# A change to a kernel

A Trainium2 kernel in raw Bass. Each change is traced through the code before it is run; then its result is given, and at the end why.

## The inputs

From the reference program:

~~~python
kernel_name = 'mk_decoder_postln_d2_seqx_r4_c2bcc1'
~~~

The reference program's inputs, by name, type and shape:

~~~text
x: float32 [2, 1024, 256]
ctx_768: float32 [2, 64, 192]
mask_1x1xSxS2_bk0: bool [1, 1, 1024, 64]
L0_attn_Wq: float32 [256, 256]
L0_attn_Wk: float32 [256, 256]
L0_attn_Wv: float32 [256, 256]
L0_attn_Wo: float32 [256, 256]
L0_attn_bo: float32 [256]
L0_xattn_W_d2v: float32 [256, 192]
L0_xattn_b_d2v: float32 [256]
L0_xattn_W_img: float32 [256, 256]
L0_xattn_b_img: float32 [256]
L0_xattn_W_txt: float32 [256, 256]
L0_xattn_b_txt: float32 [256]
L0_xattn_W_att0: float32 [128, 256]
L0_xattn_b_att0: float32 [128]
L0_xattn_W_att1: float32 [128, 256]
L0_xattn_b_att1: float32 [128]
L0_xattn_W_f1: float32 [1024, 512]
L0_xattn_b_f1: float32 [1024]
L0_xattn_W_f2: float32 [256, 1024]
L0_xattn_b_f2: float32 [256]
L0_ffn_router_W: float32 [256, 8]
L0_ffn_router_b: float32 [8]
L0_ffn_W1: float32 [8, 256, 1024]
L0_ffn_b1: float32 [8, 1024]
L0_ffn_W2: float32 [8, 1024, 256]
L0_ffn_b2: float32 [8, 256]
L1_attn_W_Q: float32 [256, 256]
L1_attn_W_K: float32 [256, 256]
L1_attn_W_V: float32 [256, 256]
L1_xattn_ln_gamma: float32 [256]
L1_xattn_ln_beta: float32 [256]
L1_xattn_Wq: float32 [256, 1024]
L1_xattn_Wkv: float32 [192, 2048]
L1_xattn_Wo: float32 [1024, 256]
L1_xattn_bo: float32 [256]
L1_ffn_w1_w: float32 [1024, 256]
L1_ffn_w1_s: float32 [1024]
L1_ffn_w2_w: float32 [1024, 256]
L1_ffn_w2_s: float32 [1024]
L1_ffn_h1_w: float32 [1024, 1024]
L1_ffn_h1_s: float32 [1024]
L1_ffn_h2_w: float32 [1024, 1024]
L1_ffn_h2_s: float32 [1024]
L1_ffn_w3_w: float32 [256, 1024]
L1_ffn_w3_s: float32 [256]
~~~

## The kernel

This version passes the check below. Parts that the changes do not touch are left out, as marked.

~~~python
from contextlib import ExitStack
# ... lines 2 to 7 stand in the diff
ALU = mybir.AluOpType
ACT = mybir.ActivationFunctionType
AX = mybir.AxisListType
RMAX = bass.bass_isa.ReduceOp.max
P = 128
B, S, D = 2, 1024, 256
N = B * S
NT = N // P
TB = S // P
KD = D // P
H, DH = 16, 16
SC, DC = 64, 192
FF = 1024
KF = FF // P
NE = 8
NS = 24
# ... lines 24 to 31 left out
class Chain:
    def __init__(self, nc, eng, sem):
        self.eng, self.sem, self.base, self.done = eng, sem, 0, 0
    def __call__(self, ins):
        self.behind(ins, 0)
    def behind(self, ins, later):
        ins.then_inc(self.sem, 1)
        self.done += 1
        self.eng.wait_ge(self.sem, self.base + self.done - later)
    def enter(self, i, per):
        self.before = self.base + self.done
        self.base, self.done, self.per = i * per + self.before, 0, per
    def leave(self, trips):
        assert self.done == self.per, f"the body has {self.done} links, not {self.per}"
        self.base, self.done = self.before + trips * self.per, 0
class Space:
    def __init__(self, nc, at, end):
        self.nc, self.at, self.end = nc, at, end
    def __call__(self, name, shape, dt):
        size = 1
        for n in shape[1:]:
            size *= n
        size *= mybir.dt.size(dt)
        t = self.nc.alloc_sbuf_tensor_at(name, shape, dt, offset=self.at)
        self.at += -(-size // 64) * 64
        assert self.at <= self.end, (name, self.at, self.end)
        return t
class Names:
    pass
def spread(ap, axis, n):
    ap = ap.unsqueeze(axis)
    shape = list(ap.shape)
    shape[axis] = n
    return ap.broadcast_to(shape)
def setup(nc, ctx, m, base):
    s = Space(nc, base, base + 212800)
    m.x = s("x_tok", [P, NT, D], F32)
    big = s.at
    m.big = big
    s.at += 131072
    m.w1e = Space(nc, big, big + 65536)("w1e", [P, NE, KD, FF], F32)
    m.w2e = Space(nc, big + 65536, big + 131072)("w2e", [P, NE, KF, D], F32)
# ... lines 74 to 82 stand in the diff
    m.s3 = s("s3", [P, D], F32)
    m.rb = s("rb", [P, NE], F32)
    m.rw = s("rw", [P, KD, NE], F32)
    m.gb = s("gb", [P, 2, KD], F32)
    m.sc1 = s("sc1", [P, 4, KF], F32)
# ... lines 88 to 94 stand in the diff
    m.hmax = s("hmax", [P, 2, KF, 2], F32)
    m.col = s("col", [P, 16], F32)
    m.bcol = s("bcol", [P, 16], F32)
    m.biasf = s("biasf", [P, 2, KF], F32)
    m.biasq = s("biasq", [P, 2, KF], F32)
    m.avg = s("avg", [P, KD, B], F32)
# ... lines 101 to 106 stand in the diff
    m.bf2 = s("bf2", [P, D], F32)
    m.kvT = s("kvT", [P, 2, B * SC], F32)
    m.kv = s("kv", [SC, 2, B, P], F32)
    m.zero = s("zero", [P, D], F32)
    m.work = s.at
# ... lines 112 to 123 left out
    m.xT = r("xT", [P, KD, N], F32)
    m.scr_b = r.at
def constants(nc, m, g, link):
    link(nc.gpsimd.memset(m.ident[:, :], 0.0))
    link(nc.gpsimd.affine_select(out=m.ident[:, :], in_=m.ident[:, :], compare_op=ALU.not_equal, fill=1.0,
                                 base=0, pattern=[[-1, P]], channel_multiplier=1))
    link(nc.gpsimd.tensor_copy(m.identb[:, :], m.ident[:, :]))
    nc.gpsimd.memset(m.ones[:, :], 1.0).then_inc(m.ones_ready, 1)
    link(nc.gpsimd.memset(m.onesb[:, :], 1.0))
    link(nc.gpsimd.affine_select(out=m.before[:, :], in_=m.onesb[:, :], compare_op=ALU.is_gt, fill=0.0,
                                 base=0, pattern=[[1, P]], channel_multiplier=-1))
# ... lines 135 to 137 left out
    link(nc.gpsimd.affine_select(out=m.tri[:, :, :], in_=m.tri[:, :, :], compare_op=ALU.is_ge, fill=0.0,
                                 base=0, pattern=[[1, H], [-1, H]], channel_multiplier=0))
    link(nc.gpsimd.memset(m.mhalf[:, :], -0.5))
    link(nc.gpsimd.memset(m.rep[:, :], 1.0))
def stage_bits(nc, m, ins):
    sem = m.sem
# ... lines 144 to 171 left out
    with nc.Block() as block:
# ... lines 173 to 188 left out
        def _(act):
# ... lines 190 to 194 left out
            act.dma_start(m.sc1[:, :, :], ins["sc1"]).then_inc(small_loaded, 16)
# ... lines 196 to 199 left out
        def _(g):
# ... lines 201 to 214 left out
            for n in range(3):
                g.wait_ge(col_ready, n + 1)
                nc.gpsimd.partition_all_reduce(m.col[:, 2 * n + 1:2 * n + 2], m.col[:, 2 * n:2 * n + 1],
                                               P, RMAX).then_inc(col_reduced, 1)
        @block.tensor
        def _(pe):
            pe.wait_ge(ones_ready := m.ones_ready, 1)
            pe.wait_ge(sums_ready, 1)
            nc.tensor.matmul(ps_sum[:, 0:8], m.ones[:, :], sums[:, :], start=True, stop=True).then_inc(sums_total, 1)
# ... lines 224 to 314 left out
def moments(nc, v, link, stats, src):
    link(nc.vector.bn_stats(stats[:, 0:6], src))
    v.sem_inc(link.sem, 1)
# ... lines 318 to 322 left out
    for lo in range(step, H, step):
# ... lines 324 to 328 left out
def stage_attn0(nc, m, ins):
    sem = m.sem
# ... lines 331 to 339 left out
    vs = [s(f"a_v{u}", [P, H, H], F32) for u in range(2)]
# ... lines 341 to 351 left out
    stats = [s(f"a_stats{u}", [P, 16], F32) for u in range(2)]
# ... lines 353 to 359 left out
    def first(t):
        return isinstance(t, int) and t == 0
    def last_step(t):
        return isinstance(t, int) and t == NT - 1
    with nc.Block() as block:
        @block.sync
        def _(sp):
            for u in range(2):
                sp.dma_start(xin[u][:, :, :], ins["xT"][u, :, :, :]).then_inc(xT_loaded[u], 16)
# ... lines 369 to 375 left out
        def _(g):
            def normed(t, u):
                g.wait_ge(var_ready, t + 1)
                power(nc, m, stats[u]).then_inc(pow_done, 1)
                g.wait_ge(x1_ready, t + 1)
                nc.gpsimd.tensor_tensor(m.x[:, bass.ds(t, 1), :], x1[u][:, :].unsqueeze(1),
                                        m.bf2[:, :].unsqueeze(1), ALU.add)
# ... lines 383 to 386 left out
        def _(pe):
# ... lines 388 to 394 left out
            def outputs(t, u):
                pe.wait_ge(attn_ready, t + 1)
                for k in range(KD):
                    last = nc.tensor.transpose(bank_t[u][:, k * P:(k + 1) * P],
                                               attn[:, :, :].rearrange("p a b -> p (a b)")[:, k * P:(k + 1) * P],
                                               m.ident[:, :])
                last.then_inc(attn_turned, 1)
                if not first(t):
                    pe.wait_ge(x1T_copied, t)
                pe.wait_ge(attnT_ready, t + 1)
                for k in range(KD):
                    last = nc.tensor.matmul(bank_o[u][:, 0:D], attnT[u][:, k, :], m.wo0[:, k, :],
                                            start=(k == 0), stop=(k == KD - 1))
                last.then_inc(out_done, 1)
# ... lines 409 to 429 left out
        def _(act):
            def prepared(t, u):
                act.wait_ge(qkv_done, t + 1)
                nc.scalar.activation(vs[u][:, :, :].rearrange("p a b -> p (a b)"), bank_v[u][:, 0:D],
                                     ACT.Copy).then_inc(v_copied, 1)
                act.wait_ge(pre_ready, t + 1)
                nc.scalar.activation(qk[u][:, :, :], qk[u][:, :, :], ACT.Exp).then_inc(exp_done, 1)
            def attn_copied(t, u):
                act.wait_ge(attn_turned, t + 1)
                nc.scalar.activation(attnT[u][:, :, :].rearrange("p k n -> p (k n)"), bank_t[u][:, 0:D],
                                     ACT.Copy).then_inc(attnT_ready, 1)
            def x1_copied(t, u):
                act.wait_ge(x1_turned, t + 1)
                nc.scalar.activation(m.xT[:, :, bass.ds(t * P, P)],
                                     bank_o[u][:, D:2 * D].rearrange("p (k n) -> p k n", k=KD),
                                     ACT.Copy).then_inc(x1T_copied, 1)
# ... lines 446 to 451 left out
            act.sem_inc(x1T_copied, 1)
# ... lines 453 to 456 left out
        def _(v):
# ... lines 458 to 468 left out
            def weights(t, u):
# ... lines 470 to 485 left out
                def part(lo, n):
# ... lines 487 to 490 left out
            def weighted(t, u):
                v.wait_ge(v_copied, t + 1)
                def part(lo, n):
# ... lines 494 to 500 left out
                v.sem_inc(attn_ready, 1)
            def summed(t, u):
                v.wait_ge(out_done, t + 1)
                link(V.tensor_tensor(r[:, :].unsqueeze(1), bank_o[u][:, 0:D].unsqueeze(1),
                                     m.x[:, bass.ds(t, 1), :], ALU.add))
                moments(nc, v, link, stats[u], r[:, :])
                V.tensor_scalar(stats[u][:, 8:9], stats[u][:, 7:8], LN_EPS, None, ALU.add).then_inc(var_ready, 1)
            def normalised(t, u):
                v.wait_ge(pow_done, t + 1)
                V.tensor_scalar(x1[u][:, :], r[:, :], stats[u][:, 6:7], stats[u][:, 9:10],
                                ALU.subtract, ALU.mult).then_inc(x1_ready, 1)
# ... lines 512 to 535 left out
def stage_mix(nc, m, ins):
    sem = m.sem
# ... lines 538 to 555 left out
    with nc.Block() as block:
        @block.gpsimd
        def _(g):
            g.wait_ge(amax_ready, 1)
            nc.gpsimd.partition_all_reduce(col[:, 1:2], col[:, 0:1], P, RMAX).then_inc(amax_reduced, 1)
# ... lines 561 to 594 left out
        def _(act):
            with act.Fori(0, JN) as j:
                for l in range(2):
                    for b in range(B):
                        act.wait_ge(sub_ready[b], j * 2 + l + 1)
                        nc.scalar.activation(pr[b][:, :, :], pr[b][:, :, :], ACT.Exp,
                                             scale=1.0 / 16.0).then_inc(exp_done[b], 1)
# ... lines 602 to 661 left out
def stage_bitffn(nc, m, ins):
    sem = m.sem
# ... lines 664 to 670 left out
    at = s("f_at", [P, KD, B], F32)
# ... lines 672 to 674 left out
    with nc.Block() as block:
        @block.gpsimd
        def _(g):
# ... lines 678 to 680 left out
            nc.gpsimd.partition_all_reduce(col[:, 5:6], col[:, 4:5], P, RMAX).then_inc(hmax_reduced, 1)
# ... lines 682 to 700 left out
        def _(v):
# ... lines 702 to 718 left out
            v.sem_inc(h_read, 4)
# ... lines 720 to 759 left out
    stats = [s(f"f_stats{u}", [P, 16], F32) for u in range(2)]
    NG = KF // 2
    def tile(j, b, u):
        return bass.ds(2 * j + b * TB + u, 1)
    with nc.Block() as block:
        @block.tensor
        def _(pe):
            def hidden(j, b, n):
                for f in range(KF):
                    if f % 2 == 0 and not (isinstance(n, int) and n == 0):
                        pe.wait_ge(g_read, (n - 1) * NG + f // 2 + 1)
                    for k in range(KD):
                        last = nc.tensor.matmul(m.banks[f // 2][:, f % 2 * BLK2:(f % 2 + 1) * BLK2],
                                                m.q["f1"][:, k, f * P:(f + 1) * P],
                                                m.qx[:, k, bass.ds(j * BLK2 + b * S, BLK2)],
                                                start=(k == 0), stop=(k == KD - 1))
                    if f % 2:
                        last.then_inc(g_done, 1)
            def turned(n):
                for u in range(2):
                    pe.wait_ge(x2_ready[u], n + 1)
                    for k in range(KD):
                        last = nc.tensor.transpose(m.banks[6 + u][:, k * P:(k + 1) * P],
                                                   x2[u][:, k * P:(k + 1) * P], m.ident[:, :])
                    last.then_inc(x2_turned[u], 1)
            def outputs(b, n):
                pe.wait_ge(qh_ready, n + 1)
                for u in range(2):
                    for k in range(KF):
                        last = nc.tensor.matmul(m.banks[4 + u][:, 0:D], qh[b][:, k, u * P:(u + 1) * P],
                                                m.q["f2"][:, k, :], start=(k == 0), stop=(k == KF - 1))
                    last.then_inc(o_done[u], 1)
# ... lines 792 to 818 left out
        def _(act):
            def hidden(b, n):
                for f in range(KF):
                    if f % 2 == 0:
                        act.wait_ge(g_done, n * NG + f // 2 + 1)
                    last = nc.scalar.activation(ht[b][:, f, :], m.banks[f // 2][:, f % 2 * BLK2:(f % 2 + 1) * BLK2],
                                                ACT.Relu, bias=m.biasq[:, b, f:f + 1], scale=m.rep[:, 0:1])
                    if f % 2:
                        last.then_inc(g_read, 1)
            def copied(n):
                for u in range(2):
                    act.wait_ge(x2_turned[u], n + 1)
                    nc.scalar.activation(x2T[u][:, :, :].rearrange("p k n -> p (k n)"), m.banks[6 + u][:, 0:D],
                                         ACT.Copy).then_inc(x2T_ready[u], 1)
# ... lines 833 to 843 left out
        def _(g):
            with g.Fori(0, J2) as j:
                for b in range(B):
                    for u in range(2):
                        g.wait_ge(var_ready[u], j * B + b + 1)
                        power(nc, m, stats[u]).then_inc(pow_done[u], 1)
# ... lines 850 to 853 left out
        def _(v):
# ... lines 855 to 862 left out
            def summed(j, b, n):
                for u in range(2):
                    v.wait_ge(o_done[u], n + 1)
                    link(nc.vector.scalar_tensor_tensor(r[u][:, :].unsqueeze(1), m.banks[4 + u][:, 0:D].unsqueeze(1),
                                                        m.rep[:, 1:2], m.x[:, tile(j, b, u), :], ALU.mult, ALU.add))
                    moments(nc, v, link, stats[u], r[u][:, :])
                    nc.vector.tensor_scalar(stats[u][:, 8:9], stats[u][:, 7:8], LN_EPS, None,
                                            ALU.add).then_inc(var_ready[u], 1)
            def logits(j, b, n):
# ... lines 872 to 875 left out
            def normalised(n):
                for u in range(2):
                    v.wait_ge(pow_done[u], n + 1)
                    nc.vector.tensor_scalar(x2[u][:, :], r[u][:, :], stats[u][:, 6:7], stats[u][:, 9:10],
                                            ALU.subtract, ALU.mult).then_inc(x2_ready[u], 1)
# ... lines 881 to 903 left out
def stage_route(nc, m, ins):
    sem = m.sem
# ... lines 906 to 925 left out
    with nc.Block() as block:
# ... lines 927 to 930 left out
        def _(g):
# ... lines 932 to 938 left out
            nc.gpsimd.tensor_copy(iota_s[:, :], iota_i[:, NE + NT:NE + NT + NS]).then_inc(iota_ready, 1)
# ... lines 940 to 955 left out
        def _(v):
# ... lines 957 to 960 left out
            V.tensor_tensor(d[:, :, :], m.logits[:, :, :], spread(t16[:, 0, :], 2, NE),
                            ALU.subtract).then_inc(diff_ready, 1)
# ... lines 963 to 993 left out
            V.tensor_copy(m.slot[:, :], t16[:, 3, :]).then_inc(slot_ready, 1)
def stage_experts(nc, m, ins):
    sem = m.sem
# ... lines 997 to 1022 left out
    with nc.Block() as block:
        @block.sync
        def _(sp):
            sp.wait_ge(m.scattered, 16 * NT)
            sp.sem_inc(xs_turned, 2)
            sp.sem_inc(y_ready, 2)
            def rows(n, u):
                sp.wait_ge(xs_turned, n + 1)
                sp.dma_start(xs[u][:, :], m.xs[bass.ds(n * P, P), :]).then_inc(xs_loaded[u], 16)
# ... lines 1032 to 1052 left out
        def _(g):
            g.sem_inc(y_free, 2)
            with g.Fori(0, TRIPS) as i:
                for u in range(2):
                    g.wait_ge(y_ready, 2 * i + u + 3)
                    g.dma_start(m.ys[bass.ds((2 * i + u) * P, P), :], y[u][:, :]).then_inc(y_stored[u], 16)
                for u in range(2):
                    g.wait_ge(y_stored[u], i * 16 + 16)
                    g.sem_inc(y_free, 1)
        @block.tensor
        def _(pe):
# ... lines 1064 to 1068 left out
            def hidden(n, u, e):
                pe.wait_ge(xsT_ready, n + 1)
                for c in range(2):
                    for k in range(KD):
                        last = nc.tensor.matmul(bank_h[u][c][:, :], xsT[u][:, k, :],
                                                m.w1e[:, bass.ds(e, 1), k, c * 512:(c + 1) * 512],
                                                start=(k == 0), stop=(k == KD - 1))
                last.then_inc(h_done, 1)
# ... lines 1077 to 1134 left out
        def _(v):
# ... lines 1136 to 1144 left out
            with v.Fori(0, TRIPS - 1) as i:
                for u in range(2):
                    rows_copied(2 * i + u + 1, 1 - u)
                    output(2 * i + u, u)
# ... lines 1149 to 1162 stand in the diff
    m.wqkv1 = s("wqkv1", [P, KD, 3 * D], F32)
# ... lines 1164 to 1182 stand in the diff
             "probT", "out_done", "out_var", "out_pow", "x5", "x5_turned", "x5_copied", "x5T_copied",
             "y_done", "y_read", "y_var", "y_pow", "y_ready", "y_stored", "y_free")
# ... lines 1185 to 1190 stand in the diff
    xn = x3
    stats = both("stats", [P, 16])
# ... lines 1193 to 1215 stand in the diff
    with nc.Block() as block:
# ... lines 1217 to 1227 stand in the diff
                    sp.dma_start(out[bass.ds(j * P + b * S, P), :], y[b][:, :]).then_inc(q["y_stored"][b], 16)
                for b in range(B):
                    sp.wait_ge(q["y_stored"][b], j * 16 + 16)
                    sp.sem_inc(q["y_free"][b], 1)
        @block.gpsimd
        def _(g):
            def powers(i, name, st):
# ... lines 1235 to 1272 stand in the diff
                pe.wait_ge(m.raws_loaded, 16 * 6)
                for n in range(2):
                    for f in range(KF):
                        c = f % 4 * P
                        for k, rows in ((0, P), (1, DC - P)):
                            last = nc.tensor.matmul(G[2 * n + f // 4][:, c:c + P],
                                                    wkv[0:rows, k, n * FF + f * P:n * FF + (f + 1) * P],
# ... lines 1280 to 1294 left out
            def folded_outputs():
                for b in range(B):
                    for c in range(4):
                        n = 4 + b * 4 + c
                        pe.wait_ge(fold_read, n - 1)
                        for h in range(4 * c, 4 * c + 4):
                            rows = slice(h % 2 * D2, (h % 2 + 1) * D2)
                            lo = h // 2 % 2 * D
# ... lines 1303 to 1307 left out
            def turned(a, src, name, done):
                for b in range(B):
                    pe.wait_ge(q[name][b], a + 1)
                    for k in range(KD):
                        last = nc.tensor.transpose(O[b][:, D + k * P:D + (k + 1) * P],
                                                   src[b][:, k * P:(k + 1) * P], m.ident[:, :])
                    last.then_inc(q[done][b], 1)
            def qkv(a, b):
                pe.wait_ge(q["x3T"][b], a + 1)
                for lo, hi, to in ((0, 2 * D, A[b][0]), (2 * D, 3 * D, A[b][1])):
                    for k in range(KD):
                        last = nc.tensor.matmul(to[:, 0:hi - lo], xT[b][:, k, :], m.wqkv1[:, k, lo:hi],
                                                start=(k == 0), stop=(k == KD - 1))
                last.then_inc(q["qkv_done"][b], 1)
            def scores(a, b):
                pe.wait_ge(q["xnT"][b], a + 1)
                for n in range(2):
                    nc.tensor.matmul(A[b][n][:, :], m.identb[:, :],
                                     m.maskb[:, bass.ds(a, 1), :].broadcast_to([P, 8, SC]),
                                     start=True, stop=False)
                    for k in range(KD):
                        last = nc.tensor.matmul(A[b][n][:, :], xT[b][:, k, :],
                                                m.M[:, b, k, n * 512:(n + 1) * 512],
                                                start=False, stop=(k == KD - 1))
                last.then_inc(q["score_done"][b], 1)
            def turned_probs(a, b):
                pe.wait_ge(q["prob"][b], a + 1)
                for k in range(KF):
                    last = nc.tensor.transpose(A[b][k // 4][:, k % 4 * P:(k % 4 + 1) * P],
                                               pr[b][:, k * P:(k + 1) * P], m.ident[:, :])
                last.then_inc(q["prob_turned"][b], 1)
            def summed(a, b):
                pe.wait_ge(q["probT"][b], a + 1)
                for k in range(KF):
# ... lines 1342 to 1380 stand in the diff
            for b in range(B):
                qkv(0, b)
            folded_queries()
            folded_outputs()
            turned(0, xn, "xn", "xn_turned")
            for b in range(B):
                scores(0, b)
            for b in range(B):
# ... lines 1389 to 1424 stand in the diff
                for b in range(B):
                    act.wait_ge(q["x3_turned"][b], a + 1)
                    nc.scalar.activation(xT[b][:, :, :].rearrange("p k n -> p (k n)"), O[b][:, D:2 * D],
                                         ACT.Copy).then_inc(q["x3T"][b], 1)
            def v_and_exp(a, b):
                act.wait_ge(q["qkv_done"][b], a + 1)
                nc.scalar.activation(vs[b][:, :, :].rearrange("p a b -> p (a b)"), A[b][1][:, 0:D],
                                     ACT.Copy).then_inc(q["v_copied"][b], 1)
                act.wait_ge(q["pre"][b], a + 1)
                nc.scalar.activation(qk[b], qk[b], ACT.Exp).then_inc(q["exp"][b], 1)
            def xn_copied(a):
                for b in range(B):
                    act.wait_ge(q["xn_turned"][b], a + 1)
# ... lines 1438 to 1445 left out
            def probs_copied(a, b):
# ... lines 1447 to 1449 left out
                for n in range(2):
                    last = nc.scalar.activation(pT[:, 4 * n:4 * n + 4, :].rearrange("p k n -> p (k n)"),
                                                A[b][n][:, :], ACT.Copy)
                last.then_inc(q["probT"][b], 1)
# ... lines 1454 to 1473 stand in the diff
                    for c in range(2):
                        last = nc.scalar.activation(t[:, 4 * c:4 * c + 4, :].rearrange("p f c -> p (f c)"),
                                                    G[2 * n + c][:, :], ACT.Copy)
# ... lines 1477 to 1505 left out
            for b in range(B):
                score_exp(0, b)
# ... lines 1508 to 1513 stand in the diff
                x3_copied(a)
                first(j, 5, 6)
                v_and_exp(a, 0)
                v_and_exp(a, 1)
                first(j, 6, KF)
                hidden(j, 0, 0, KF)
# ... lines 1520 to 1534 left out
        def _(v):
            link = m.vlink
            link.eng = v
            V = nc.vector
            def variance(stats, src, done):
                moments(nc, v, link, stats, src)
                V.tensor_scalar(stats[:, 8:9], stats[:, 7:8], LN_EPS, None, ALU.add).then_inc(done, 1)
# ... lines 1542 to 1557 stand in the diff
                    link(V.tensor_reduce(mx[b][:, 0, :], g32, AX.X, ALU.max))
                    V.tensor_tensor(qk[b].rearrange("p (g n) -> p g n", n=16), g32, spread(mx[b][:, 0, :], 2, 16),
                                    ALU.subtract).then_inc(q["pre"][b], 1)
                for b in range(B):
# ... lines 1562 to 1568 left out
                    def part(lo):
# ... lines 1570 to 1585 left out
                for b in range(B):
                    normed(b, a, xn[b][:, :], x4[b][:, :], "x4_pow").then_inc(q["xn"][b], 1)
# ... lines 1588 to 1604 left out
                for b in range(B):
                    v.wait_ge(q["out_done"][b], a + 1)
                    link(V.tensor_tensor(r[b][:, :], O[b][:, 0:D], x4[b][:, :], ALU.add))
                    variance(stats[b], r[b][:, :], q["out_var"][b])
# ... lines 1609 to 1619 stand in the diff
                                         ALU.add))
                    variance(ystats[b], y[b][:, :], q["y_var"][b])
                for b in range(B):
                    v.wait_ge(q["y_pow"][b], j + 1)
                    V.tensor_scalar(y[b][:, :], y[b][:, :], ystats[b][:, 6:7], ystats[b][:, 9:10], ALU.subtract,
                                    ALU.mult).then_inc(q["y_ready"][b], 1)
            for b in range(B):
# ... lines 1627 to 1641 stand in the diff
        m = Names()
        setup(nc, ctx, m, SBUF_BASE)
        m.xs = nc.dram_tensor("expert_rows", (NS * P, D), F32, kind="Internal").ap()
        m.ys = nc.dram_tensor("expert_out", (NS * P, D), F32, kind="Internal").ap()
        for stage in STAGES:
            own = []
            def sem(name):
                own.append(nc.alloc_semaphore(name))
                return own[-1]
# ... lines 1651 to 1654 left out
        m.sem = m.keep
# ... lines 1656 to 1716 left out
    ins = {name[3:]: nc.dram_tensor(name, a.shape, mybir.dt.from_np(a.dtype), kind="ExternalInput").ap()
           for name, a in arrays.items()}
# ... lines 1719 to 1722 left out
~~~

## The check

Each version is built for the chip and then run in the instruction-level simulator with its race detector on. The run must end, and the outputs must be finite and agree with the reference within bounds. A version can fail by a data race, a semaphore race, a deadlock, NaN or inf, wrong values, a read of memory that it has not written, or a refusal by the build. The simulator fills memory that was never written with NaN and refuses most reads of bytes that still belong to an earlier tile.

## Change 1, to the kernel above

~~~diff
--- before.py
+++ after.py
@@ -2,6 +2,7 @@
 import concourse.bass as bass
 from concourse import mybir
 F32 = mybir.dt.float32
+F32R = mybir.dt.float32r
 BF16 = mybir.dt.bfloat16
 U8 = mybir.dt.uint8
 U32 = mybir.dt.uint32
@@ -74,9 +75,6 @@
     m.scr = big + 131072 - 32768
     m.ident = s("ident", [P, P], F32)
     m.identb = s("identb", [P, P], BF16)
-    m.ones = s("ones", [P, P], F32)
-    m.onesb = s("onesb", [P, P], BF16)
-    m.before = s("before", [P, P], BF16)
     m.mhalf = s("mhalf", [P, 1], F32)
     m.maskb = s("maskb", [P, TB, SC], BF16)
     m.bo1 = s("bo1", [P, D], F32)
@@ -88,7 +86,6 @@
     m.slot = s("slot", [P, NT], U32)
     m.gate = s("gate", [P, NT], F32)
     m.te = s("te", [P, NS], U32)
-    m.logits = s("logits", [P, NT, NE], F32)
     m.wscale = s("wscale", [P, 8], F32)
     m.amax = s("amax", [P, NT], F32)
     m.amaxf = s("amaxf", [P, 8], F32)
@@ -101,6 +98,10 @@
     m.avgq = s("avgq", [P, KD, B], BF16)
     m.rep = s("rep", [P, 2], F32)
     m.late_work = s.at
+    m.ones = s("ones", [P, P], F32)
+    m.onesb = s("onesb", [P, P], BF16)
+    m.before = s("before", [P, P], BF16)
+    m.logits = s("logits", [P, NT, NE], F32)
     m.seg = s("seg", [P, H, H], F32)
     m.tri = s("tri", [P, H, H], F32)
     m.bo0 = s("bo0", [P, D], F32)
@@ -1149,14 +1150,18 @@
             rows_copied(NS - 1, 1)
             output(NS - 2, 0)
             output(NS - 1, 1)
+def two_names(s, name, shape):
+    at = s.at
+    whole = s(name, shape, F32)
+    return whole, s.nc.alloc_sbuf_tensor_at(name + "_reduced", shape, F32R, offset=at)
 def late_map(nc, m):
     s = Space(nc, m.big, m.big + 131072)
-    m.w1 = s("ffn_w1", [P, KD, FF], F32)
-    m.w2 = s("ffn_w2", [P, KD, FF], F32)
-    m.wh1 = s("ffn_h1", [P, KF, FF], F32)
+    m.w1 = two_names(s, "ffn_w1", [P, KD, FF])
+    m.w2 = two_names(s, "ffn_w2", [P, KD, FF])
+    m.wh1 = two_names(s, "ffn_h1", [P, KF, FF])
     m.late = s.at
-    m.wh2 = s("ffn_h2", [P, KF, FF], F32)
-    m.w3 = s("ffn_w3", [P, KF, D], F32)
+    m.wh2 = two_names(s, "ffn_h2", [P, KF, FF])
+    m.w3 = two_names(s, "ffn_w3", [P, KF, D])
     m.cross = s.at
     m.M = s("cross_M", [P, B, KD, FF], F32)
     m.Nv = s("cross_N", [P, B, KF, D], F32)
@@ -1164,19 +1169,21 @@
     m.y = [s(f"y{b}", [P, D], F32) for b in range(B)]
 def stage_layer1(nc, m, ins, out):
     sem = m.sem
+    PAIR = 2 * P
     late_map(nc, m)
-    m.attn1_loaded, m.ffn_loaded = sem("attn1_loaded"), sem("ffn_loaded")
+    m.attn1_loaded = sem("attn1_loaded")
     kv_done, kv_ready = sem("x_kv_done"), sem("x_kv_ready")
     fold_done, fold_read = sem("x_fold_done"), sem("x_fold_read")
     gathered, rest_gathered = sem("d_gathered"), sem("d_rest_gathered")
     wkv, wqT, wo, cx = m.raw_wkv, m.raw_wqT, m.raw_wo, m.raw_ctx
     late = Space(nc, m.late_work, m.end)
-    m.g = late("g_rows", [P, NT, D], F32)
+    g_rows = late("g_rows", [P, NT, D], F32)
+    lows = Space(nc, m.late_work, m.late_work + 16384)
+    hidden_lo = [two_names(lows, f"n_h{n}_lo", [P, KF, PAIR]) for n in "AB"]
     s = Space(nc, m.late, m.late + 32768)
     KT = s("x_KT", [P, KF, B * SC], F32)
     VT = s("x_VT", [P, KF, B * SC], F32)
     FOLDS = B * KD + B * 4
-    PAIR = 2 * P
     pair = lambda name: [sem(f"{name}{b}") for b in range(B)]
     names = ("var", "pow", "x3", "x3_turned", "x3T", "qkv_done", "v_copied", "pre", "exp", "attn_var", "attn_pow",
              "x4_var", "x4_pow", "xn", "xn_turned", "xnT", "score_done", "sub", "sexp", "prob", "prob_turned",
@@ -1185,6 +1192,7 @@
     q = {n: pair("d_" + n) for n in names}
     ab_done, ab_read, h0_ready = sem("n_ab_done"), sem("n_ab_read"), sem("n_h0_ready")
     h1_done, h1_ready, h2_done, h2_ready = sem("n_h1_done"), sem("n_h1_ready"), sem("n_h2_done"), sem("n_h2_ready")
+    h1_halves, h2_halves = sem("n_h1_halves"), sem("n_h2_halves")
     s = Space(nc, late.at, m.raw_at + 16384)
     both = lambda name, shape: [s(f"d_{name}{b}", shape, F32) for b in range(B)]
     r, x3, x4 = (both(n, [P, D]) for n in ("r", "x3", "x4"))
@@ -1193,23 +1201,29 @@
     ystats = both("ystats", [P, 16])
     mx = both("mx", [P, 2, 2 * H])
     xT = both("xT", [P, KD, P])
-    vs = both("v", [P, H, H])
+    vs = [t[:, :, :].rearrange("p k (e h) -> p (k e) h", h=H) for t in xT]
     pr = both("pr", [P, FF])
     qk = [t[:, 0:2 * D] for t in pr]
     pT = s("d_pT", [P, KF, P], F32)
     TWO = 2
     prod = [[pT[:, 0:4, :].rearrange("p k n -> p (k n)"), pT[:, 4:8, :].rearrange("p k n -> p (k n)"),
              pr[b][:, 2 * D:4 * D]] for b in range(B)]
-    T = s("d_T", [P, DH, DH], F32)
+    T = x4[0][:, :].rearrange("p (d e) -> p d e", d=DH)
+    x5T = [two_names(s, f"d_x5T_{n}", [P, KD, B, P]) for n in ("hi", "lo")]
+    low_bits = s("n_low_bits", [P, 8], F32)
+    general = s("n_general", [P, 1], U32)
     s = Space(nc, m.raw_at + 16384, m.end)
-    hA = s("n_hA", [P, KF, PAIR], F32)
-    hB = s("n_hB", [P, KF, PAIR], F32)
+    hA = [two_names(s, "n_hA_hi", [P, KF, PAIR]), hidden_lo[0]]
+    hB = [two_names(s, "n_hB_hi", [P, KF, PAIR]), hidden_lo[1]]
     A = [m.banks[3 * b:3 * b + 2] for b in range(B)]
     O = [m.banks[3 * b + 2] for b in range(B)]
     F = m.banks[6:8]
     G = [F[0], F[1], O[0], O[1]]
-    x5T = m.g[:, :, :].rearrange("p (b t) (k n) -> p k b t n", b=B, k=KD)
-    y, scaleof = m.y, m.sc1
+    y = m.y
+    split, bits_reduced, general_ready = sem("n_split"), sem("n_bits_reduced"), sem("n_general_ready")
+    bits_ready, weights_ready = sem("n_bits_ready"), sem("n_weights_ready")
+    w_loaded = [sem(f"w_loaded{n}") for n in range(5)]
+    x_summed = sem("d_x_summed")
     LAST = TB - 1
     def tile(i, b):
         return bass.ds(i + b * TB, 1)
@@ -1217,11 +1231,11 @@
         @block.sync
         def _(sp):
             sp.dma_start(m.wqkv1[:, :, :], ins["wqkv1"]).then_inc(m.attn1_loaded, 16)
-            for t, name in ((m.w1, "w1"), (m.w2, "w2"), (m.wh1, "h1")):
-                sp.dma_start(t[:, :, :], ins["F_" + name]).then_inc(m.ffn_loaded, 16)
+            for n, (t, name) in enumerate(((m.w1, "w1"), (m.w2, "w2"), (m.wh1, "h1"))):
+                sp.dma_start(t[0][:, :, :], ins["F_" + name]).then_inc(w_loaded[n], 16)
             sp.wait_ge(fold_done, FOLDS)
-            sp.dma_start(m.w3[:, :, :], ins["F_w3"]).then_inc(m.ffn_loaded, 16)
-            sp.dma_start(m.wh2[:, :, :], ins["F_h2"]).then_inc(m.ffn_loaded, 16)
+            sp.dma_start(m.w3[0][:, :, :], ins["F_w3"]).then_inc(w_loaded[3], 16)
+            sp.dma_start(m.wh2[0][:, :, :], ins["F_h2"]).then_inc(w_loaded[4], 16)
             with sp.Fori(0, TB) as j:
                 for b in range(B):
                     sp.wait_ge(q["y_ready"][b], j + 1)
@@ -1235,38 +1249,60 @@
                 for b in range(B):
                     g.wait_ge(q[name][b], i + 1)
                     power(nc, m, st[b]).then_inc(q[name.replace("var", "pow")][b], 1)
+            link = m.glink
+            link.eng = g
             def gates(j, lo, hi):
                 for f in range(lo, hi):
+                    whole, factor = hA[1][0][:, f, :], hB[1][0][:, f, :]
                     g.wait_ge(ab_read, j * KF + f + 1)
-                    nc.gpsimd.tensor_tensor(hA[:, f, :], hA[:, f, :], hB[:, f, :], ALU.mult).then_inc(h0_ready, 1)
-            def turn(a, j):
-                if j is not None:
-                    gates(j, 0, 2)
-                if a is not None:
-                    powers(a, "var", stats)
-                if j is not None:
-                    gates(j, 2, KF)
-                if a is not None:
-                    powers(a, "attn_var", stats)
-                    powers(a, "x4_var", stats)
-                    powers(a, "out_var", stats)
-                    for b in range(B):
-                        g.wait_ge(q["x5"][b], a + 1)
-                        nc.gpsimd.tensor_copy(m.x[:, tile(a, b), :], r[b][:, :].unsqueeze(1)) \
-                            .then_inc(q["x5_copied"][b], 1)
-                if j is not None:
-                    powers(j, "y_var", ystats)
+                    nc.gpsimd.tensor_tensor(hA[0][1][:, f, :], whole, factor, ALU.mult)
+                    link(nc.gpsimd.tensor_tensor(whole, whole, factor, ALU.mult))
+                    nc.gpsimd.tensor_tensor(hA[1][1][:, f, :], whole, hA[0][1][:, f, :].bitcast(F32),
+                                            ALU.subtract).then_inc(h0_ready, 1)
+            def lower_parts(j, n, lo, hi):
+                dst, halves, ready = ((hB, h1_halves, h1_ready), (hA, h2_halves, h2_ready))[n]
+                for f in range(lo, hi):
+                    g.wait_ge(halves, j * KF + f + 1)
+                    nc.gpsimd.tensor_tensor(dst[1][1][:, f, :], dst[1][0][:, f, :], dst[0][1][:, f, :].bitcast(F32),
+                                            ALU.subtract).then_inc(ready, 1)
+            def x5_copied(a):
+                for b in range(B):
+                    g.wait_ge(q["x5"][b], a + 1)
+                    nc.gpsimd.tensor_copy(m.x[:, tile(a, b), :], r[b][:, :].unsqueeze(1)) \
+                        .then_inc(q["x5_copied"][b], 1)
             for u in range(2):
                 g.wait_ge(m.y_stored[u], 16 * (NS // 2))
             for t in range(TB):
                 for b in range(B):
                     n = t + b * TB
-                    g.indirect_dma_start(m.g[:, n, :], None, m.ys, bass.IndirectOffsetOnAxis(m.slot[:, n:n + 1], 0)) \
+                    g.indirect_dma_start(g_rows[:, n, :], None, m.ys, bass.IndirectOffsetOnAxis(m.slot[:, n:n + 1], 0)) \
                         .then_inc(rest_gathered if t else gathered, 16)
-            turn(0, None)
-            with g.Fori(0, LAST) as i:
-                turn(i + 1, i)
-            turn(None, LAST)
+            powers(0, "var", stats)
+            powers(0, "attn_var", stats)
+            powers(0, "x4_var", stats)
+            powers(0, "out_var", stats)
+            x5_copied(0)
+            g.wait_ge(bits_ready, 1)
+            nc.gpsimd.partition_all_reduce(low_bits[:, 7:8], low_bits[:, 6:7], P, RMAX).then_inc(bits_reduced, 1)
+            with g.Fori(0, LAST) as j:
+                a = j + 1
+                link.enter(j, KF)
+                gates(j, 0, 4)
+                powers(a, "var", stats)
+                gates(j, 4, KF)
+                lower_parts(j, 0, 0, KF)
+                lower_parts(j, 1, 0, 1)
+                powers(a, "attn_var", stats)
+                powers(a, "x4_var", stats)
+                lower_parts(j, 1, 1, KF)
+                powers(a, "out_var", stats)
+                x5_copied(a)
+                powers(j, "y_var", ystats)
+            link.leave(LAST)
+            gates(LAST, 0, KF)
+            lower_parts(LAST, 0, 0, KF)
+            lower_parts(LAST, 1, 0, KF)
+            powers(LAST, "y_var", ystats)
         @block.tensor
         def _(pe):
             def keys_and_values():
@@ -1342,39 +1378,74 @@
                     last = nc.tensor.matmul(O[b][:, 0:D], pT[:, k, :], m.Nv[:, b, k, :],
                                             start=(k == 0), stop=(k == KF - 1))
                 last.then_inc(q["out_done"][b], 1)
-            def first(j, lo, hi):
+            def operand(ap, fast):
+                return ap if fast else ap.bitcast(F32)
+            def first(j, lo, hi, fast):
                 for f in range(lo, hi):
                     if f < 2:
-                        pe.wait_ge(q["x5T_copied"][f], j + 1)
+                        pe.wait_ge(split, j + 1)
                         pe.wait_ge(q["y_read"][f], j + 1)
-                        if f == 0:
-                            pe.wait_ge(q["x5T_copied"][1], j + 1)
                     else:
                         pe.wait_ge(ab_read, j * KF + f - 1)
                     for n, w in enumerate((m.w1, m.w2)):
-                        for k in range(KD):
-                            last = nc.tensor.matmul(F[f % 2][:, n * PAIR:(n + 1) * PAIR], w[:, k, f * P:(f + 1) * P],
-                                                    x5T[:, k, :, bass.ds(j, 1), :],
-                                                    start=(k == 0), stop=(k == KD - 1))
+                        for c in range(2 * KD):
+                            k, part = c // 2, c % 2
+                            last = nc.tensor.matmul(F[f % 2][:, n * PAIR:(n + 1) * PAIR],
+                                                    w[fast][:, k, f * P:(f + 1) * P],
+                                                    operand(x5T[part][1][:, k, :, :], fast),
+                                                    start=(c == 0), stop=(c == 2 * KD - 1))
                     last.then_inc(ab_done, 1)
-            def hidden(j, n, lo, hi):
-                w, src, done, ready, before = ((m.wh1, hA, h1_done, h1_ready, h0_ready),
-                                               (m.wh2, hB, h2_done, h2_ready, h1_ready))[n]
+            def hidden(j, n, lo, hi, fast):
+                w, src, done, halves, before = ((m.wh1, hA, h1_done, h1_halves, h0_ready),
+                                                (m.wh2, hB, h2_done, h2_halves, h1_ready))[n]
                 for f in range(lo, hi):
                     if f == 0:
                         pe.wait_ge(before, j * KF + KF)
                     elif f >= 2:
-                        pe.wait_ge(ready, j * KF + f - 1)
-                    for k in range(KF):
-                        last = nc.tensor.matmul(F[f % 2][:, 0:PAIR], w[:, k, f * P:(f + 1) * P], src[:, k, :],
-                                                start=(k == 0), stop=(k == KF - 1))
+                        pe.wait_ge(halves, j * KF + f - 1)
+                    for c in range(2 * KF):
+                        k, part = c // 2, c % 2
+                        last = nc.tensor.matmul(F[f % 2][:, 0:PAIR], w[fast][:, k, f * P:(f + 1) * P],
+                                                operand(src[part][1][:, k, :], fast),
+                                                start=(c == 0), stop=(c == 2 * KF - 1))
                     last.then_inc(done, 1)
-            def final(j, b):
+            def final(j, b, fast):
                 pe.wait_ge(h2_ready, j * KF + KF)
-                for k in range(KF):
-                    last = nc.tensor.matmul(F[b][:, 0:D], hA[:, k, b * P:(b + 1) * P], m.w3[:, k, :],
-                                            start=(k == 0), stop=(k == KF - 1))
+                for c in range(2 * KF):
+                    k, part = c // 2, c % 2
+                    last = nc.tensor.matmul(F[b][:, 0:D], operand(hA[part][1][:, k, b * P:(b + 1) * P], fast),
+                                            m.w3[fast][:, k, :], start=(c == 0), stop=(c == 2 * KF - 1))
                 last.then_inc(q["y_done"][b], 1)
+            def turns(fast):
+                with pe.Fori(0, LAST) as j:
+                    a = j + 1
+                    first(j, 0, 5, fast)
+                    turned(a, x3, "x3", "x3_turned")
+                    first(j, 5, 6, fast)
+                    qkv(a, 0)
+                    qkv(a, 1)
+                    first(j, 6, KF, fast)
+                    hidden(j, 0, 0, KF, fast)
+                    hidden(j, 1, 0, 4, fast)
+                    turned(a, xn, "xn", "xn_turned")
+                    hidden(j, 1, 4, 5, fast)
+                    scores(a, 0)
+                    scores(a, 1)
+                    hidden(j, 1, 5, 6, fast)
+                    turned_probs(a, 0)
+                    hidden(j, 1, 6, 7, fast)
+                    summed(a, 0)
+                    turned_probs(a, 1)
+                    hidden(j, 1, 7, 8, fast)
+                    summed(a, 1)
+                    final(j, 0, fast)
+                    final(j, 1, fast)
+                    turned(a, r, "x5", "x5_turned")
+                first(LAST, 0, KF, fast)
+                hidden(LAST, 0, 0, KF, fast)
+                hidden(LAST, 1, 0, KF, fast)
+                final(LAST, 0, fast)
+                final(LAST, 1, fast)
             keys_and_values()
             turned(0, x3, "x3", "x3_turned")
             pe.wait_ge(m.attn1_loaded, 16)
@@ -1389,36 +1460,14 @@
                 turned_probs(0, b)
                 summed(0, b)
             turned(0, r, "x5", "x5_turned")
-            pe.wait_ge(m.ffn_loaded, 16 * 5)
-            with pe.Fori(0, LAST) as j:
-                a = j + 1
-                first(j, 0, 5)
-                turned(a, x3, "x3", "x3_turned")
-                first(j, 5, 6)
-                qkv(a, 0)
-                qkv(a, 1)
-                first(j, 6, KF)
-                hidden(j, 0, 0, KF)
-                hidden(j, 1, 0, 4)
-                turned(a, xn, "xn", "xn_turned")
-                hidden(j, 1, 4, 5)
-                scores(a, 0)
-                scores(a, 1)
-                hidden(j, 1, 5, 6)
-                turned_probs(a, 0)
-                hidden(j, 1, 6, 7)
-                summed(a, 0)
-                turned_probs(a, 1)
-                hidden(j, 1, 7, 8)
-                summed(a, 1)
-                final(j, 0)
-                final(j, 1)
-                turned(a, r, "x5", "x5_turned")
-            first(LAST, 0, KF)
-            hidden(LAST, 0, 0, KF)
-            hidden(LAST, 1, 0, KF)
-            final(LAST, 0)
-            final(LAST, 1)
+            for n in range(5):
+                pe.wait_ge(w_loaded[n], 16)
+            pe.wait_ge(weights_ready, 1)
+            wide = pe.value_load(general[0:1, 0:1], min_val=0, max_val=65535)
+            with pe.If(wide < 1):
+                turns(True)
+            with pe.Else():
+                turns(False)
         @block.scalar
         def _(act):
             def x3_copied(a):
@@ -1454,20 +1503,23 @@
             def x5_copied(a):
                 for b in range(B):
                     act.wait_ge(q["x5_turned"][b], a + 1)
-                    nc.scalar.activation(m.g[:, tile(a, b), :], O[b][:, D:2 * D].unsqueeze(1),
+                    nc.scalar.activation(x5T[0][1][:, :, b, :], O[b][:, D:2 * D].rearrange("p (k n) -> p k n", k=KD),
                                          ACT.Copy).then_inc(q["x5T_copied"][b], 1)
             def first(j, lo, hi):
                 for f in range(lo, hi):
                     act.wait_ge(ab_done, j * KF + f + 1)
-                    nc.scalar.activation(hA[:, f, :], F[f % 2][:, 0:PAIR], ACT.Silu, scale=m.sc1[:, 0, f:f + 1])
-                    nc.scalar.activation(hB[:, f, :], F[f % 2][:, PAIR:2 * PAIR], ACT.Copy,
+                    nc.scalar.activation(hA[1][0][:, f, :], F[f % 2][:, 0:PAIR], ACT.Silu,
+                                         scale=m.sc1[:, 0, f:f + 1])
+                    nc.scalar.activation(hB[1][0][:, f, :], F[f % 2][:, PAIR:2 * PAIR], ACT.Copy,
                                          scale=m.sc1[:, 1, f:f + 1]).then_inc(ab_read, 1)
             def hidden(j, n, lo, hi):
-                dst, done, ready = ((hB, h1_done, h1_ready), (hA, h2_done, h2_ready))[n]
+                dst, done, halves = ((hB, h1_done, h1_halves), (hA, h2_done, h2_halves))[n]
                 for f in range(lo, hi):
                     act.wait_ge(done, j * KF + f + 1)
-                    nc.scalar.activation(dst[:, f, :], F[f % 2][:, 0:PAIR], ACT.Gelu,
-                                         scale=m.sc1[:, 2 + n, f:f + 1]).then_inc(ready, 1)
+                    nc.scalar.activation(dst[0][1][:, f, :], F[f % 2][:, 0:PAIR], ACT.Gelu,
+                                         scale=m.sc1[:, 2 + n, f:f + 1])
+                    nc.scalar.activation(dst[1][0][:, f, :], F[f % 2][:, 0:PAIR], ACT.Gelu,
+                                         scale=m.sc1[:, 2 + n, f:f + 1]).then_inc(halves, 1)
             def keys_and_values():
                 for n, t in enumerate((KT, VT)):
                     act.wait_ge(kv_done, n + 1)
@@ -1508,6 +1560,14 @@
             for b in range(B):
                 probs_copied(0, b)
             x5_copied(0)
+            act.wait_ge(general_ready, 1)
+            wide = act.value_load(general[0:1, 0:1], min_val=0, max_val=65535)
+            with act.If(wide < 1):
+                for w in (m.w1, m.w2, m.wh1, m.wh2, m.w3):
+                    last = nc.scalar.activation(w[1][:, :, :], w[0][:, :, :], ACT.Copy)
+                last.then_inc(weights_ready, 1)
+            with act.Else():
+                act.sem_inc(weights_ready, 1)
             with act.Fori(0, LAST) as j:
                 a = j + 1
                 first(j, 0, 5)
@@ -1542,16 +1602,29 @@
             def normed(b, i, out, src, name):
                 v.wait_ge(q[name][b], i + 1)
                 return V.tensor_scalar(out, src, stats[b][:, 6:7], stats[b][:, 9:10], ALU.subtract, ALU.mult)
+            def experts_added(n):
+                return V.scalar_tensor_tensor(m.x[:, n:n + 1, :], g_rows[:, n:n + 1, :], m.gate[:, n:n + 1], m.x[:, n:n + 1, :],
+                                              ALU.mult, ALU.add)
+            def x5_split(a):
+                for b in range(B):
+                    v.wait_ge(q["x5T_copied"][b], a + 1)
+                    last = V.tensor_tensor(x5T[1][1][:, :, b, :], O[b][:, D:2 * D].rearrange("p (k n) -> p k n", k=KD),
+                                           x5T[0][1][:, :, b, :].bitcast(F32), ALU.subtract)
+                last.then_inc(split, 1)
+            def checked(n, w):
+                v.wait_ge(w_loaded[n], 16)
+                halves = w[0][:, :, :].rearrange("p k n -> p (k n)").bitcast(mybir.dt.uint16) \
+                    .rearrange("p (n t) -> p n t", t=2)
+                link(V.tensor_reduce(low_bits[:, n:n + 1], halves[:, :, 0], AX.X, ALU.max))
             def attention(a):
                 for b in range(B):
-                    if not isinstance(a, int):
+                    variance(stats[b], m.x[:, tile(a, b), :].rearrange("p a d -> p (a d)"), q["var"][b])
+                for b in range(B):
+                    normed(b, a, x3[b][:, :].unsqueeze(1), m.x[:, tile(a, b), :], "pow").then_inc(q["x3"][b], 1)
+                if not isinstance(a, int):
+                    for b in range(B):
                         v.wait_ge(q["x5_copied"][b], a)
                         v.wait_ge(q["x5_turned"][b], a)
-                    link(V.scalar_tensor_tensor(r[b][:, :].unsqueeze(1), m.g[:, tile(a, b), :],
-                                                m.gate[:, tile(a, b)], m.x[:, tile(a, b), :], ALU.mult, ALU.add))
-                    variance(stats[b], r[b][:, :], q["var"][b])
-                for b in range(B):
-                    normed(b, a, x3[b][:, :], r[b][:, :], "pow").then_inc(q["x3"][b], 1)
                 for b in range(B):
                     g32 = A[b][0][:, :].rearrange("p (g n) -> p g n", n=16)
                     v.wait_ge(q["qkv_done"][b], a + 1)
@@ -1609,11 +1682,13 @@
                 for b in range(B):
                     normed(b, a, r[b][:, :], r[b][:, :], "out_pow").then_inc(q["x5"][b], 1)
                     v.wait_ge(q["x5"][b], a + 1)
-            def outputs(j):
+            def outputs(j, a=None):
                 for b in range(B):
                     v.wait_ge(q["y_done"][b], j + 1)
                     v.wait_ge(q["y_free"][b], j + 1)
                     V.tensor_tensor(y[b][:, :], F[b][:, 0:D], m.s3[:, :], ALU.mult).then_inc(q["y_read"][b], 1)
+                if a is not None:
+                    x5_split(a)
                 for b in range(B):
                     v.wait_ge(q["y_read"][b], j + 2)
                     link(V.tensor_tensor(y[b][:, :].unsqueeze(1), y[b][:, :].unsqueeze(1), m.x[:, tile(j, b), :],
@@ -1627,15 +1702,28 @@
                 v.sem_inc(q["y_read"][b], 1)
                 v.sem_inc(q["y_free"][b], 1)
             v.wait_ge(gathered, 16 * B)
+            for b in range(B):
+                link(experts_added(b * TB))
             attention(0)
+            x5_split(0)
             v.wait_ge(rest_gathered, 16 * (NT - B))
+            for t in range(1, TB):
+                for b in range(B):
+                    n = t + b * TB
+                    link(experts_added(n))
+            for n, w in enumerate((m.w1, m.w2, m.wh1, m.w3, m.wh2)):
+                checked(n, w)
+            link(V.tensor_reduce(low_bits[:, 5:6], low_bits[:, 0:5], AX.X, ALU.max))
+            V.tensor_copy(low_bits[:, 6:7], low_bits[:, 5:6]).then_inc(bits_ready, 1)
+            v.wait_ge(bits_reduced, 1)
+            V.tensor_copy(general[:, :], low_bits[:, 7:8]).then_inc(general_ready, 1)
             with v.Fori(0, LAST) as i:
                 link.enter(i, ATTN1_LINKS + FFN1_LINKS)
                 attention(i + 1)
-                outputs(i)
+                outputs(i, i + 1)
             link.leave(LAST)
             outputs(LAST)
-ATTN1_LINKS = B * (4 + 1 + 3 + 32 + 4 + 4 + 1 + 2 + 2 + 4)
+ATTN1_LINKS = B * (3 + 1 + 3 + 32 + 4 + 4 + 1 + 2 + 2 + 4)
 FFN1_LINKS = B * 4
 def build(nc, ins, out):
     with ExitStack() as ctx:
~~~

### Trace

1. Inventory.
 - F32R is added.
 - `ones`, `onesb`, `before` and `logits` move behind `late_work`.
 - `two_names` gives each FFN weight an F32 name and an F32R name.
 - `m.g` becomes `g_rows`, and `hidden_lo` lies over it.
 - `vs` aliases `xT`, and `T` aliases `x4[0]`.
 - `x5T` becomes a hi/lo pair, and `low_bits` and `general` are new.
 - hA and hB become hi/lo pairs.
 - New semaphores are `split`, the halves, the bits group, `weights_ready`, `w_loaded` and `x_summed`.
 - GpSimd is reordered with `gates` and `lower_parts`.
 - PE doubles its matmuls and runs `turns` under If/Else.
 - ACT writes two Gelus and rounds the weights under If.
 - DVE adds experts up front, checks low bits and runs `x5_split`.
 - The link constant goes from 4 to 3.

2. Space. The moved tensors take 512 + 256 + 256 + 512 = 1536 bytes, so `late_work` starts 1536 lower and the total is unchanged. In the `d_` space, `v` (2048) and `T` (1024) leave. `x5T` (2 x 2048), `low_bits` (64) and `general` (64) arrive, for a growth of 1152. Against a fixed `raw_at` the end falls by 384 bytes. Where `raw_at` is set is left out.

3. Could the moved constants be overwritten while needed? `g_rows` is gathered in this stage, after `y_stored`. The printed uses of `ones`, `before` and `logits` belong to the bits, ffn and route stages. No printed line of layer 1 reads them.

4. Does `hidden_lo` clobber `g_rows`? Each part is 8*256*4 = 8192 bytes, so two fill exactly 16384. DVE reads tiles 0 and 8 before attention(0) and the other 14 afterwards, each with a link wait. Only then come `checked`, `bits_ready` and `general_ready`. ACT waits `general_ready` before `first(0)`, and GpSimd writes there only after `ab_read`. Every write is ordered behind the reads.

5. Weights. Order on sync: w1, w2, wh1 take `w_loaded` 0 to 2, then w3 takes 3 and wh2 takes 4. DVE enumerates (w1, w2, wh1, w3, wh2), the same indices. The old shared semaphore is gone, and each new one receives a single 16. ACT's in-place copy follows `general_ready`, after the DVE reads. PE waits all five and `weights_ready`, then reads `w[True]`, which is the F32R name written by ACT, or `w[False]`, the DMA's F32 name. `general` is written by DVE before either value_load. Its largest value is 65535, inside the declared range. If the low halves are zero, the reduced name holds the same weights. Otherwise operands are bitcast to F32. ACT increments `weights_ready` once in both branches.

6. Is the startup a cycle? ACT finishes x5_copied(0) and waits `general_ready`. DVE needs `x5T_copied`, the loads and `bits_reduced`. GpSimd finishes x5_copied(0), which needs only x5 from attention(0), then reduces after `bits_ready`. PE has already turned x5. The loads of w3 and wh2 need `fold_done`, whose folds PE issues before scores(0). No edge points back.

7. `x5T` has one slot instead of eight tiles. In trip j=0, first(0) reads it. PE turns x5(1) after final(0), ACT waits `x5_turned` 2 and writes hi, and DVE waits `x5T_copied` 2 and writes lo. The Trainium skill's TensorE page says matmuls complete in program order, so the old reads are finished. DVE reads O[0] while ACT may read O[1], which are separate banks. PE next writes O with the x3 transpose of tile 2, behind first(1), which waits `split` >= 2. For the last trip j=6, x5_split(7) makes `split` 8, and first(7) waits 8. outputs(LAST) has no split.

8. The r waits moved below the x3 write, and `xn = x3`. Can x3 be overwritten before PE turned xn? For a=1, DVE has passed x5_split(0), whose `x5T_copied` follows `x5_turned`, itself behind xn_turned on PE. For a=2, x5_split(1) gives the same. variance and normed now read m.x, and do not touch r. `stats` is rewritten only after `out_pow` was waited. The r lines in the left-out middle come after the moved waits.

9. Aliases. ACT writes `vs[b]` after `qkv_done`, when PE has read xT. ACT overwrites it with xnT only after DVE made xn. The rearrangement gives 2*8 rows of 16 contiguous elements, matching [16,16]. For `T` over `x4[0]`, the uses of T and the first write of x4 lie in left-out lines, so the order for b=1 cannot be checked.

10. `gates`, f=0. GpSimd writes rounded hi from silu times factor, then the full product in place with a link wait, then lo = product - hi. The third reads what the first and second wrote. The link wait is on the second, issued behind the first, and each Q7 core handles its own partitions in sequence. The Trainium skill's PSUM page calls GpSimdE's queue strict FIFO, and its GPSIMD page warns only of partitions another core wrote, which elementwise work does not read. Links per trip are 4+4 = KF = 8, so `leave` asserts true. `m.glink`'s creation is left out.

11. hidden values. At j=0, PE hidden(0) waits `h0_ready` 8, and for f=2 `h1_halves` 1, which ACT raises on its second Gelu, so both reads of F[0] are over. hidden(1) waits `h1_ready` 8, final waits `h2_ready` 8; both are raised after the subtraction. At j=7 these become 64. Before first(j+1) rewrites hA, ACT waits `ab_done`, behind final(j). hB low is rewritten only after `h0_ready` released PE.

12. GpSimd order. powers(a,"var") follows four gates, and PE has issued first 0..4 by then, with x3_copied after five firsts on ACT. lower_parts(j,0) needs `h1_halves` 8, without attn_pow. lower_parts(j,1,0,1) needs `h2_halves` 1, from a matmul PE issues before it waits for xn. lower_parts(j,1,1,KF) follows x4_var, and PE's hidden(1,4) follows xn. out_var is last and PE final waits only `h2_ready`. ACT's exact later order is partly left out, but the known PE order shows no cycle.

13. DVE links: the removed sum reduces 4 to 3 per batch. `outputs` keeps its 4 and x5_split has no link, so the trip total agrees. `y_read` starts at 1, is 2 after outputs(0), and first(1) waits 2.

14. Precision. Each activation is a rounded hi plus a rounded remainder, accumulated in one group with start at c=0 and stop at the last. first writes two column halves of one bank in sequence, each group closed before the next. Matmul outputs are 256 columns, within a bank.

15. Forecast: no printed line yields a fault. The riskiest access is `hidden_lo` over `g_rows`, closed by `act.wait_ge(general_ready, 1)`. Remaining doubt is T over x4[0], the branch form and unseen placement. A pass is the likelier result.

Verdict before the run: it passes the check (chance of passing: 80 in 100).

### Result

The version passed the check.

## Why change 1 passed

A near version read memory that it had not written, or went out of bounds:

~~~text
RuntimeError: Attempt to read data for sbuf tensor d_x5T_hi_3522 (id: 187) accessed memory that's potentially conflicting with
  - d_x5T_hi_reduced_3523 (line 1156, 
~~~

From that version to this one (the hunks that bear on the fault; one other is left out):

~~~diff
--- before.py
+++ after.py
@@ -1256,7 +1256,7 @@
                     whole, factor = hA[1][0][:, f, :], hB[1][0][:, f, :]
                     g.wait_ge(ab_read, j * KF + f + 1)
+                    nc.gpsimd.tensor_tensor(hA[0][1][:, f, :], whole, factor, ALU.mult)
                     link(nc.gpsimd.tensor_tensor(whole, whole, factor, ALU.mult))
-                    link(nc.gpsimd.tensor_scalar(hA[0][1][:, f, :], whole, 1.0, None, ALU.mult))
-                    nc.gpsimd.tensor_tensor(hA[1][1][:, f, :], whole, hA[0][0][:, f, :],
+                    nc.gpsimd.tensor_tensor(hA[1][1][:, f, :], whole, hA[0][1][:, f, :].bitcast(F32),
                                             ALU.subtract).then_inc(h0_ready, 1)
             def lower_parts(j, n, lo, hi):
@@ -1264,5 +1264,5 @@
                 for f in range(lo, hi):
                     g.wait_ge(halves, j * KF + f + 1)
-                    nc.gpsimd.tensor_tensor(dst[1][1][:, f, :], dst[1][0][:, f, :], dst[0][0][:, f, :],
+                    nc.gpsimd.tensor_tensor(dst[1][1][:, f, :], dst[1][0][:, f, :], dst[0][1][:, f, :].bitcast(F32),
                                             ALU.subtract).then_inc(ready, 1)
             def x5_copied(a):
@@ -1379,4 +1379,6 @@
                                             start=(k == 0), stop=(k == KF - 1))
                 last.then_inc(q["out_done"][b], 1)
+            def operand(ap, fast):
+                return ap if fast else ap.bitcast(F32)
             def first(j, lo, hi, fast):
                 for f in range(lo, hi):
@@ -1391,5 +1393,5 @@
                             last = nc.tensor.matmul(F[f % 2][:, n * PAIR:(n + 1) * PAIR],
                                                     w[fast][:, k, f * P:(f + 1) * P],
-                                                    x5T[part][fast][:, k, :, :],
+                                                    operand(x5T[part][1][:, k, :, :], fast),
                                                     start=(c == 0), stop=(c == 2 * KD - 1))
                     last.then_inc(ab_done, 1)
@@ -1405,5 +1407,5 @@
                         k, part = c // 2, c % 2
                         last = nc.tensor.matmul(F[f % 2][:, 0:PAIR], w[fast][:, k, f * P:(f + 1) * P],
-                                                src[part][fast][:, k, :],
+                                                operand(src[part][1][:, k, :], fast),
                                                 start=(c == 0), stop=(c == 2 * KF - 1))
                     last.then_inc(done, 1)
@@ -1412,5 +1414,5 @@
                 for c in range(2 * KF):
                     k, part = c // 2, c % 2
-                    last = nc.tensor.matmul(F[b][:, 0:D], hA[part][fast][:, k, b * P:(b + 1) * P],
+                    last = nc.tensor.matmul(F[b][:, 0:D], operand(hA[part][1][:, k, b * P:(b + 1) * P], fast),
                                             m.w3[fast][:, k, :], start=(c == 0), stop=(c == 2 * KF - 1))
                 last.then_inc(q["y_done"][b], 1)
@@ -1608,5 +1610,5 @@
                     v.wait_ge(q["x5T_copied"][b], a + 1)
                     last = V.tensor_tensor(x5T[1][1][:, :, b, :], O[b][:, D:2 * D].rearrange("p (k n) -> p k n", k=KD),
-                                           x5T[0][0][:, :, b, :], ALU.subtract)
+                                           x5T[0][1][:, :, b, :].bitcast(F32), ALU.subtract)
                 last.then_inc(split, 1)
             def checked(n, w):
~~~

The riskiest spot is the activation operand pairs that `two_names` gives two tensor names at one offset. ACT writes the high part of x5 through `x5T[0][1]`, the name `d_x5T_hi_reduced`. Nothing ever writes `x5T[0][0]`, the name `d_x5T_hi`. The near version's `x5_split` read `x5T[0][0]`, and its message names exactly this pair: a read of `d_x5T_hi` conflicting with `d_x5T_hi_reduced`. The message does not print the reading instruction. It is likely this DVE subtraction, since PE's reads wait on `split`.

This version reads `x5T[0][1][:, :, b, :].bitcast(F32)`: the writer's name, seen as F32. `gates` and `lower_parts` do the same for the high hidden parts. `operand(ap, fast)` does it for PE's wide branch.

The other uses of a first name are sound because that name is written first. ACT writes `hA[1][0]` and `dst[1][0]` afresh for each block before GpSimd reads them. The DMA writes `w[0]` before DVE, ACT or the wide branch reads it, and `w[1]` is read only in the branch that wrote it.

The rule comes from the message: the simulator refuses most reads, under one tensor name, of bytes held under another. For the read in `x5_split` the bytes and the semaphore order are the same either way, so it is a checker rule. A chip run is not run.

The trace in hindsight. The forecast was right, but the trace passed over the access that the near run shows to be fragile. Step 5 checked names for the weights only; step 7 checked the order of `x5T`, not the name that `x5_split` reads; step 10 used the high part without its name.

Step 12, "PE has issued first 0..4 by then": the fourth gate waits `ab_read` 4, which proves only first 0..3. Step 12, "out_var is last": `x5_copied(a)` and `powers(j, "y_var", ystats)` follow it.

Step 9 left T over `x4[0]` open, and step 12 rested partly on left-out ACT lines. Step 15 added placement and the branch form. The pass settles these for the simulated run only; each If/Else takes one branch in it, and which one ran is not shown.

To carry over. When a change gives the same bytes two tensor names for two dtypes, check for each read which name wrote those bytes last, and whether the read uses that name with a bitcast or the other name.
